# A change to a kernel

A Trainium2 kernel in raw Bass. Each change is traced through the code before it is run; then its result is given, and at the end why.

## The inputs

The reference program's inputs, by name, type and shape:

~~~text
L0_attn_x: float32 [8, 256, 128]
L0_attn_Wq: float32 [128, 128]
L0_attn_bq: float32 [128]
L0_attn_Wk: float32 [128, 128]
L0_attn_bk: float32 [128]
L0_attn_Wv: float32 [128, 128]
L0_attn_bv: float32 [128]
L0_attn_Wo: float32 [128, 128]
L0_attn_bo: float32 [128]
L0_ffn_gate_w: float32 [16, 128]
L0_ffn_w1: float32 [16, 128, 512]
L0_ffn_w2: float32 [16, 512, 128]
L1_attn_Wq: float32 [128, 128]
L1_attn_bq: float32 [128]
L1_attn_Wk: float32 [128, 128]
L1_attn_bk: float32 [128]
L1_attn_Wv: float32 [128, 128]
L1_attn_bv: float32 [128]
L1_attn_Wo: float32 [128, 128]
L1_attn_bo: float32 [128]
L1_ffn_W1: float32 [128, 512]
L1_ffn_b1: float32 [512]
L1_ffn_W2: float32 [512, 128]
L1_ffn_b2: float32 [128]
~~~

## The kernel

This version passes the check below. Parts that the changes do not touch are left out, as marked.

~~~python
from contextlib import ExitStack
import concourse.bass as bass
from concourse import mybir
F32 = mybir.dt.float32
BF16 = mybir.dt.bfloat16
U32 = mybir.dt.uint32
ALU = mybir.AluOpType
ACT = mybir.ActivationFunctionType
AX_X = mybir.AxisListType.X
P = 128
BATCH, SEQ, DM = 8, 256, 128
HEADS = 16
HD = DM // HEADS
HV = HD + 1
TILES = BATCH * SEQ // P
TOKENS = TILES * P
CH = 4
CHUNKS = TILES // CH
CT = CH * P
KT = SEQ // P
GROUPS = 4
JH = HEADS // GROUPS
ITERS = BATCH * GROUPS
VW = JH * HV
TOPU = 27
ROUNDS = 4
MASKED = 1024.0
SCALE = HD ** -0.5
EPS = 1e-5
NEG = -3.0e38
EXPERTS, HID = 16, 512
HC = HID // P
CAP = 160
CAPH = CAP // 2
SLOTS = EXPERTS * CAP
RING = 8
XB = 4
ER = TILES * EXPERTS
PARTS = 3
STACK = PARTS * PARTS * HD
def build(nc, x, w0, bqk0, bv0, bo0, gate, w1, w2, w5, bqk1, bv1, bo1, ffw1, ffb1, ffw2, ffb2,
          ident_d, neg_ident_d, hmask_d, cos_d, sin_d, triu_d, rev_d, spill_d, out):
    with ExitStack() as ctx:
        def sb(name, shape, dt=F32):
            return ctx.enter_context(nc.sbuf_tensor(name, shape, dt))
        def sem(name):
            return ctx.enter_context(nc.semaphore(name))
        def pair(name):
            return [sem(f"{name}0"), sem(f"{name}1")]
        dispatched = nc.dram_tensor("dispatched", (SLOTS + TOKENS, DM), F32, kind="Internal").ap()
        parts_d = nc.dram_tensor("parts_d", (BATCH, 2, PARTS, HD, HEADS * SEQ), BF16, kind="Internal").ap()
        expert_out = nc.dram_tensor("expert_out", (SLOTS, DM), F32, kind="Internal").ap()
        ident = sb("ident", [P, P])
        neg_half = sb("neg_half", [P, TILES])
        warm = sb("warm", [P, 1])
        hmask = sb("hmask", [P, HEADS])
        wqkvo = [sb("wqkvo0", [P, 4, DM]), sb("wqkvo1", [P, 6, DM])]
        bqk = [sb("bqk0_sb", [P, 2]), sb("bqk1_sb", [P, 4])]
        bv_b = [sb("bv0_sb", [P, DM]), sb("bv1_sb", [P, DM])]
        bo_b = [sb("bo0_sb", [P, DM]), sb("bo1_sb", [P, DM])]
        cos_t = sb("cos_t", [P, CT])
        sin_t = sb("sin_t", [P, CT])
        gate_sb = sb("gate_sb", [P, EXPERTS])
        triu = sb("triu", [P, P])
        zero_rows = sb("zero_rows", [P, DM])
        triu_b = sb("triu_b", [P, P], BF16)
        ones_b = sb("ones_b", [P, P], BF16)
        rev = sb("rev", [P, TILES, EXPERTS])
        spill = sb("spill", [P, TILES])
        ffw1_sb = sb("ffw1_sb", [P, HID])
        ffw2_sb = sb("ffw2_sb", [P, HC, DM])
        ffb1_sb = sb("ffb1_sb", [P, HC])
        ffb2_b = sb("ffb2_b", [P, DM])
        ring = sb("ring", [P, 2, RING * HID])
        w1_ring = ring[:, 0, :].rearrange("p (r h) -> p r h", r=RING)
        w2_ring = ring[:, 1, :].rearrange("p (r c d) -> p r c d", r=RING, c=HC)
        stack = ring[:].rearrange("p a n -> p (a n)").bitcast(BF16).rearrange("p (r n) -> p r n", n=SEQ)
        x_sb = sb("x_sb", [P, TILES, DM])
        xn_all = sb("xn_all", [P, TILES, DM])
        stats = sb("stats", [P, TILES, 6])
        ln_mv = sb("ln_mv", [P, TILES, 2])
        ln_ve = sb("ln_ve", [P, TILES])
        ln_rstd = sb("ln_rstd", [P, TILES])
        rowsT = sb("rowsT", [P, 2, CT])
        rope_t = sb("rope_t", [P, 2, 2, CT])
        qk_all = sb("qk_all", [P, 2, TOKENS])
        q_st = sb("q_st", [P, JH, SEQ])
        v_all = sb("v_all", [P, TILES, GROUPS, VW])
        v_st = sb("v_st", [P, KT, JH, 32])
        ot_sb = sb("ot_sb", [P, SEQ])
        top = sb("top", [P, 2, 4, 8 * ROUNDS])
        peak = sb("peak", [P, 2, 4])
        rest = sb("rest", [P, 4, SEQ])
        mask = sb("mask", [P, 2, 4, SEQ])
        k_st = sb("k_st", [P, JH, SEQ])
        neg_ident = sb("neg_ident", [P, P])
        row_max = sb("row_max", [P, 4, 2])
        negm = sb("negm", [P, 2, 4])
        s_sb = sb("s_sb", [P, 2, 4, SEQ])
        e_sb = sb("e_sb", [P, 2, 4, SEQ])
        pt_sb = sb("pt_sb", [P, 2, 2, KT, SEQ])
        recip = sb("recip", [P, KT, JH])
        hT = sb("hT", [P, 2, HC, CT])
        rope = [e_sb[:].rearrange("p a b n -> p (a b n)").rearrange("p (i j n) -> p i j n", i=2, j=2), rope_t]
        parts = [hT[:, s].rearrange("p c n -> p (c n)").bitcast(BF16).rearrange("p (a i n) -> p a i n", i=2, n=CT) for s in range(2)]
        left = s_sb[:, 0].rearrange("p u n -> p (u n)").rearrange("p (i n) -> p i n", i=2)
        logits = sb("logits", [P, TILES, EXPERTS])
        rt = sb("rt", [P, 4, TILES, EXPERTS])
        mask_b = sb("mask_b", [P, TILES, EXPERTS], BF16)
        rs = sb("rs", [P, 9, TILES])
        slot_idx = sb("slot_idx", [P, TILES], U32)
        back_idx = sb("back_idx", [P, TILES], U32)
        xg = sb("xg", [CAPH, 2, XB * 2, DM])
        y_sb = sb("y_sb", [CAPH, RING, 2, DM])
        ehT = sb("ehT", [P, 2, HC, CAP])
        xeT = sb("xeT", [P, 2, CAP])
        yT = sb("yT", [P, 2, CAP])
        ps = ctx.enter_context(nc.psum_tensor("ps", [P, 8, 512], F32))
        x_in = [sem(f"x_in{c}") for c in range(CHUNKS)]
        consts_in, late_in, route_in, ff_in = sem("consts_in"), sem("late_in"), sem("route_in"), sem("ff_in")
        setup_done = sem("setup_done")
        setup_dve = sem("setup_dve")
        stats_done = sem("stats_done")
        ln_step = sem("ln_step")
        rstd_done = sem("rstd_done")
        normed = sem("normed")
        bias_added = sem("bias_added")
        rows_T = sem("rows_T")
        rowsT_saved = sem("rowsT_saved")
        proj_done = pair("proj_done")
        q_saved, k_saved, v_saved = pair("q_saved"), pair("k_saved"), pair("v_saved")
        rope_in = sem("rope_in")
        rope_step_q, rope_step_k = sem("rope_step_q"), sem("rope_step_k")
        q_staged, v_staged = sem("q_staged"), pair("v_staged")
        scores_done = pair("scores_done")
        k_staged = sem("k_staged")
        top_step = sem("top_step")
        peak_done, tops_done, mask_go = sem("peak_done"), sem("tops_done"), sem("mask_go")
        masked = sem("masked")
        max_done = sem("max_done")
        neg_done = sem("neg_done")
        exp_done = sem("exp_done")
        scores_saved = sem("scores_saved")
        probs_T = pair("probs_T")
        pt_done = pair("pt_done")
        pt_done_v = sem("pt_done_v")
        pv_done = pair("pv_done")
        ot_saved = pair("ot_saved")
        ctx_T = pair("ctx_T")
        recip_done, ctx_done = pair("recip_done"), pair("ctx_done")
        out_done, res_done = pair("out_done"), pair("res_done")
        logits_done, logits_saved = sem("logits_done"), sem("logits_saved")
        rstep = sem("rstep")
        gate_exp = sem("gate_exp")
        mask_done = sem("mask_done")
        cum_done = sem("cum_done")
        slots_ready = sem("slots_ready")
        zeroed = sem("zeroed")
        scattered = sem("scattered")
        xg_in = [sem(f"xg_in{s}") for s in range(2)]
        w_in = [sem(f"w_in{r}") for r in range(RING)]
        w_again = [sem(f"w_again{r}") for r in range(RING)]
        xe_T, xeT_done = sem("xe_T"), sem("xeT_done")
        eh_done, relu_done = sem("eh_done"), sem("relu_done")
        ey_done, yT_saved = sem("ey_done"), sem("yT_saved")
        y_turned, y_saved = sem("y_turned"), sem("y_saved")
        y_out = sem("y_out")
        gathered = [sem(f"gathered{c}") for c in range(CHUNKS)]
        moe_added = sem("moe_added")
        h_done, h_saved_a, h_saved_v = sem("h_done"), sem("h_saved_a"), sem("h_saved_v")
        ff_done, added = sem("ff_done"), sem("added")
        part_made, left_made, parts_out, stack_zeroed, stack_in = (sem(n) for n in (
            "part_made", "left_made", "parts_out", "stack_zeroed", "stack_in"))
        stored = sem("stored")
        block = ctx.enter_context(nc.Block())
        ps_q, ps_k, ps_v, ps_qr, ps_kr = (ps[:, i, :] for i in range(2, 7))
        ps_down = ps[:, 3, :]
        def ps_T(m):
            return ps[:, m % 2, :]
        def ps_qkv0(c):
            own, other = c % 2, 1 - c % 2
            return [ps[:, i, :] for i in ((2, 3, 4) if c == 0 else (other, own, other))]
        def ps_out(L):
            return ps[:, 2 if L else 1, :]
        ps_logits = ps[:, 0, 0:CH * EXPERTS]
        ps_scores0 = ps[:, 2:4, :].rearrange("p a (b n) -> p (a b) n", b=KT)
        def ps_scores(hp):
            return ps[:, 2 * hp:2 * hp + 2, :].rearrange("p a (b n) -> p (a b) n", b=KT)
        ps_o = ps[:, 6, 0:SEQ]
        ps_ctx = ps[:, 7, 0:SEQ]
        def staggered(a, b):
            order = [(a, 0), (a, 1)] + [e for c in range(2, CHUNKS) for e in ((a, c), (b, c - 2))]
            return order + [(b, CHUNKS - 2), (b, CHUNKS - 1)]
        IN0 = [("qkv0", c) for c in range(CHUNKS)]
        OUT0 = [e for c in range(CHUNKS) for e in (("out0", c), ("gates", c))]
        IN1 = [("qkv1", c) for c in range(CHUNKS)]
        OUT1 = staggered("out1", "mlp")
        AT = {e: m for m, e in enumerate(IN0 + OUT0 + IN1 + OUT1)}
        LEAD = 3
        OUT_LAG = 3
        OUT_AT = [(c + 1) * ITERS // CHUNKS - 1 + OUT_LAG for c in range(CHUNKS - 1)]
        LOOPS = list(zip([LEAD] + [i + 2 for i in OUT_AT], OUT_AT + [ITERS - 1]))
        NORMS = {"qkv0": 0, "gates": 1, "qkv1": 2, "mlp": 3}
        def mask_unit(engine, hp, u):
            engine.tensor_scalar(mask[:, hp, u, :], s_sb[:, hp, u, :], top[:, hp, u, TOPU - 1:TOPU], peak[:, hp, u:u + 1],
                                 ALU.is_lt, ALU.add).then_inc(masked, 1)
        def rotate(engine, queue, c, j, step, done):
            r = rope[c % 2]
            queue.wait_ge(rope_in, 4 * c + 2 * j + 2)
            for i, f in enumerate((cos_t, sin_t)):
                engine.tensor_tensor(r[:, i, j, :], r[:, i, j, :], f[:], ALU.mult).then_inc(step, 1)
            queue.wait_ge(step, 2 * c + 2)
            engine.tensor_tensor(qk_all[:, j, c * CT:(c + 1) * CT], r[:, 0, j, :], r[:, 1, j, :], ALU.add).then_inc(done, 1)
        @block.sync
        def _(sp):
            rows = x.rearrange("b (t p) d -> p (b t) d", p=P)
            for c in range(CHUNKS):
                sp.dma_start(x_sb[:, c * CH:(c + 1) * CH, :], rows[:, c * CH:(c + 1) * CH, :]).then_inc(x_in[c], 16)
            for dst, src in ((ident[:], ident_d), (neg_ident[:], neg_ident_d), (hmask[:], hmask_d), (wqkvo[0][:], w0), (bqk[0][:], bqk0),
                             (bv_b[0][:], bv0.partition_broadcast(P)), (bo_b[0][:], bo0.partition_broadcast(P))):
                sp.dma_start(dst, src).then_inc(consts_in, 16)
            for dst, src in ((wqkvo[1][:], w5), (bqk[1][:], bqk1), (bv_b[1][:], bv1.partition_broadcast(P)),
                             (bo_b[1][:], bo1.partition_broadcast(P)), (cos_t[:], cos_d), (sin_t[:], sin_d)):
                sp.dma_start(dst, src).then_inc(late_in, 16)
            for dst, src in ((gate_sb[:], gate), (triu[:], triu_d), (rev[:], rev_d), (spill[:], spill_d)):
                sp.dma_start(dst, src).then_inc(route_in, 16)
            for dst, src in ((ffw1_sb[:], ffw1), (ffw2_sb[:], ffw2.rearrange("(c p) d -> p c d", p=P)),
                             (ffb1_sb[:], ffb1), (ffb2_b[:], ffb2.partition_broadcast(P))):
                sp.dma_start(dst, src).then_inc(ff_in, 16)
            for r in range(RING):
                sp.dma_start(w1_ring[:, r], w1[r]).then_inc(w_in[r], 16)
                sp.dma_start(w2_ring[:, r], w2[r].rearrange("(c p) d -> p c d", p=P)).then_inc(w_in[r], 16)
            sp.wait_ge(setup_dve, 2)
            sp.dma_start(dispatched[0:SLOTS, :].rearrange("(a p) d -> p a d", p=P), zero_rows[:].unsqueeze(1).to_broadcast([P, SLOTS // P, DM])).then_inc(zeroed, 16)
            sp.wait_ge(scattered, 16 * TILES)
            def load_rows(i, s):
                e0 = i * RING + s * XB
                sp.dma_start(xg[:, s], dispatched[bass.ds(e0 * CAP, XB * CAP), :].rearrange("(a p) d -> p a d", p=CAPH))\
                    .then_inc(xg_in[s], 16)
            def store_rows(i, r):
                e = i * RING + r
                sp.wait_ge(y_saved, i * RING + r + 1)
                sp.dma_start(expert_out[bass.ds(e * CAP, CAP), :].rearrange("(a p) d -> p a d", p=CAPH), y_sb[:, r])\
                    .then_inc(y_out, 16)
            load_rows(0, 0)
            load_rows(0, 1)
            for r in range(RING):
                store_rows(0, r)
                if r % XB == XB - 1:
                    load_rows(1, r // XB)
            for r in range(RING):
                store_rows(1, r)
            sp.wait_ge(stack_zeroed, 2 * RING)
            for c in range(CHUNKS):
                sp.wait_ge(part_made, PARTS * (c + 1))
                for b in (2 * c, 2 * c + 1):
                    for a in range(PARTS):
                        for i in range(2):
                            sp.dma_start(parts_d[b, i, a].rearrange("d (h t) -> h d t", h=HEADS),
                                         parts[c % 2][:, a, i, b % 2 * SEQ:(b % 2 + 1) * SEQ]).then_inc(parts_out, 16)
                    sp.wait_ge(parts_out, 16 * 2 * PARTS * (b + 1))
                    if b >= 2:
                        sp.wait_ge(scores_done[1], 2 * GROUPS * (b - 1))
                    if b:
                        sp.wait_ge(stack_in, 16 * 4 * b)
                    rows = b % 2 * 2 * HEADS
                    for a in range(PARTS):
                        sp.dma_start(stack[a * STACK // PARTS:(a + 1) * STACK // PARTS, rows:rows + HEADS, :],
                                     parts_d[b, 0, a].unsqueeze(0).to_broadcast([PARTS, HD, HEADS * SEQ])).then_inc(stack_in, 16)
                    sp.dma_start(stack[0:STACK, rows + HEADS:rows + 2 * HEADS, :],
                                 parts_d[b, 1].rearrange("a d n -> (a d) n").unsqueeze(0).to_broadcast([PARTS, PARTS * HD, HEADS * SEQ]))\
                        .then_inc(stack_in, 16)
            with sp.Fori(0, CHUNKS) as c:
                sp.wait_ge(added, c + 1)
                sp.dma_start(out.rearrange("b (t p) d -> p (b t) d", p=P)[:, bass.ds(c * CH, CH), :],
                             x_sb[:, bass.ds(c * CH, CH), :]).then_inc(stored, 16)
            sp.wait_ge(stored, 16 * CHUNKS)
        @block.gpsimd
        def _(pool):
            nc.gpsimd.memset(neg_half[:], -0.5).then_inc(setup_done, 1)
            nc.gpsimd.memset(v_st[:], 0.0).then_inc(setup_done, 1)
            nc.gpsimd.memset(v_all[:], 1.0).then_inc(setup_done, 1)
            def rstd(n, c):
                pool.wait_ge(ln_step, (CH + 1) * (n * CHUNKS + c + 1))
                if n == 0 and c == 0:
                    pool.wait_ge(setup_done, 1)
                cs = slice(c * CH, (c + 1) * CH)
                nc.gpsimd.tensor_tensor(ln_rstd[:, cs], ln_ve[:, cs], neg_half[:, cs], ALU.pow).then_inc(rstd_done, 1)
            def add_bias(n, c, bias):
                pool.wait_ge(normed, CH * (n * CHUNKS + c + 1))
                xs = x_sb[:, c * CH:(c + 1) * CH, :]
                nc.gpsimd.tensor_tensor(xs, xs, bias[:].unsqueeze(1).to_broadcast([P, CH, DM]), ALU.add).then_inc(bias_added, 1)
            def spread(dst, i, it, hp):
                b, g = it // GROUPS, it % GROUPS
                src = qk_all[:, i, bass.ds(b * SEQ, SEQ)].unsqueeze(1).to_broadcast([P, 2, SEQ])
                m = hmask[:, bass.ds(g * JH + 2 * hp, 2)].unsqueeze(2).to_broadcast([P, 2, SEQ])
                return nc.gpsimd.tensor_tensor(dst[:, 2 * hp:2 * hp + 2, :], src, m, ALU.mult)
            def stage_q(it, hp):
                if it is not first:
                    pool.wait_ge(scores_done[0], 2 * it + hp - 1)
                spread(q_st, 0, it, hp).then_inc(q_staged, 1)
            def leave(c, a):
                pool.wait_ge(part_made, PARTS * c + a + 1)
                whole = qk_all[:, :, c * CT:(c + 1) * CT] if a == 0 else left
                nc.gpsimd.tensor_tensor(left, whole, parts[c % 2][:, a], ALU.subtract).then_inc(left_made, 1)
            def stage_k(it, hp):
                if it is not first:
                    pool.wait_ge(probs_T[0], 2 * (2 * it + hp - 1))
                spread(k_st, 1, it, hp).then_inc(k_staged, 1)
            def masks(it, hp):
                n = 2 * it + hp
                pool.wait_ge(peak_done, n + 1)
                if it is not first:
                    pool.wait_ge(probs_T[0], 2 * (n - 1))
                pool.wait_ge(tops_done, 4 * n + 4)
                pool.sem_inc(mask_go, 1)
                for u in range(4):
                    mask_unit(nc.gpsimd, hp, u)
            def stage_v(L, it):
                b, g = it // GROUPS, it % GROUPS
                if it is not first:
                    pool.wait_ge(pv_done[L], 2 * it)
                nc.gpsimd.tensor_copy(
                    v_st[:, :, :, 0:HV],
                    v_all[:, bass.ds(b * KT, KT), bass.ds(g, 1), :].rearrange("p t a (j d) -> p t (a j) d", d=HV),
                ).then_inc(v_staged[L], 1)
            first = 0
            def serve0():
                pool.wait_ge(q_saved[0], 1)
                def half(it, hp, values, following):
                    if following is not None:
                        stage_q(following, hp)
                    stage_k(it, hp)
                    if values is not None and hp == 0:
                        stage_v(0, values)
                    masks(it, hp)
                def step(it):
                    half(it, 0, it - 1, it + 1)
                    half(it, 1, it - 1, it + 1)
                stage_q(first, 0)
                stage_q(first, 1)
                pool.wait_ge(k_saved[0], 1)
                pool.wait_ge(v_saved[0], CH)
                pool.wait_ge(setup_done, 3)
                for it in range(LEAD):
                    for hp in range(2):
                        n = 2 * it + hp
                        half(it, hp, it - 1 if it else None, it + 1)
                        if n + 2 < CHUNKS:
                            rstd(0, n + 2)
                        if n < CHUNKS:
                            add_bias(0, n, bo_b[0])
                pool.wait_ge(q_saved[0], CHUNKS)
                pool.wait_ge(k_saved[0], CHUNKS)
                pool.wait_ge(v_saved[0], TILES)
                for c, (start, end) in enumerate(LOOPS):
                    with pool.Fori(start, end) as it:
                        step(it)
                    if c < len(OUT_AT):
                        step(end)
                        step(end + 1)
                        rstd(1, c)
                half(ITERS - 1, 0, ITERS - 2, None)
                stage_k(ITERS - 1, 1)
                stage_v(0, ITERS - 1)
            def serve1():
                pool.wait_ge(q_saved[1], CHUNKS)
                pool.wait_ge(v_saved[1], TILES)
                stage_v(1, first)
                done = 2
                for c in range(1, CHUNKS):
                    for a in range(PARTS):
                        stage_v(1, done + a - 1)
                        if a:
                            leave(c, a - 1)
                    end = ITERS if c == CHUNKS - 1 else c * ITERS // CHUNKS
                    for t in range(c - 1, CHUNKS if c == CHUNKS - 1 else c):
                        add_bias(2, t, bo_b[1])
                    with pool.Fori(done + PARTS, end) as it:
                        stage_v(1, it - 1)
                    done = end
                stage_v(1, ITERS - 1)
            rstd(0, 0)
            rstd(0, 1)
            pool.wait_ge(consts_in, 16 * 7)
            serve0()
            rstd(1, CHUNKS - 1)
            pool.wait_ge(zeroed, 16)
            pool.wait_ge(slots_ready, 2)
            for t in range(TILES):
                pool.indirect_dma_start(dispatched[:, :], bass.IndirectOffsetOnAxis(slot_idx[:, t:t + 1], 0),
                                        xn_all[:, t, :], None).then_inc(scattered, 16)
            for r in range(RING):
                pool.wait_ge(ey_done, r + 1)
                pool.dma_start(w1_ring[:, r], w1[RING + r]).then_inc(w_again[r], 16)
                pool.dma_start(w2_ring[:, r], w2[RING + r].rearrange("(c p) d -> p c d", p=P)).then_inc(w_again[r], 16)
            pool.wait_ge(y_out, 16 * EXPERTS)
            pool.wait_ge(scattered, 16 * TILES)
            for c in range(CHUNKS + 1):
                if c < CHUNKS:
                    for t in range(c * CH, (c + 1) * CH):
                        pool.indirect_dma_start(xn_all[:, t, :], None, expert_out[:, :],
                                                bass.IndirectOffsetOnAxis(back_idx[:, t:t + 1], 0)).then_inc(gathered[c], 16)
                if c:
                    rstd(2, c - 1)
            pool.wait_ge(late_in, 16 * 6)
            for c in range(CHUNKS):
                rotate(nc.gpsimd, pool, c, 0, rope_step_q, q_saved[1])
                if c == 0:
                    for a in range(PARTS - 1):
                        leave(0, a)
            serve1()
            pool.wait_ge(ff_in, 16 * 4)
            for c in range(CHUNKS):
                rstd(3, c)
                if c:
                    add_bias(3, c - 1, ffb2_b)
            add_bias(3, CHUNKS - 1, ffb2_b)
        @block.scalar
        def _(act):
            def save_rowsT(use, c):
                m = AT[use, c]
                act.wait_ge(rows_T, m + 1)
                nc.scalar.activation(rowsT[:, m % 2, :], ps_T(m), ACT.Copy).then_inc(rowsT_saved, 1)
            def save_q(c):
                act.wait_ge(proj_done[0], 3 * c + 1)
                nc.scalar.activation(qk_all[:, 0, c * CT:(c + 1) * CT], ps_qkv0(c)[0], ACT.Identity, bias=bqk[0][:, 0:1]).then_inc(q_saved[0], 1)
            def save_rope(c):
                if c >= 2:
                    act.wait_ge(q_saved[1], c - 1)
                    act.wait_ge(k_saved[1], c - 1)
                for n, (i, j, p) in enumerate(((0, 0, ps_q), (1, 0, ps_qr), (0, 1, ps_k), (1, 1, ps_kr))):
                    act.wait_ge(proj_done[1], 5 * c + 1 + n)
                    nc.scalar.activation(rope[c % 2][:, i, j, :], p, ACT.Identity, bias=bqk[1][:, 2 * i + j:2 * i + j + 1]).then_inc(rope_in, 1)
            def part(c, a):
                if a == 0:
                    act.wait_ge(q_saved[1], c + 1)
                    act.wait_ge(k_saved[1], c + 1)
                    if c >= 2:
                        act.wait_ge(parts_out, 16 * 4 * PARTS * (c - 1))
                else:
                    act.wait_ge(left_made, (PARTS - 1) * c + a)
                whole = qk_all[:, :, c * CT:(c + 1) * CT] if a == 0 else left
                nc.scalar.activation(parts[c % 2][:, a], whole, ACT.Copy).then_inc(part_made, 1)
            def save_logits(c):
                act.wait_ge(logits_done, c + 1)
                nc.scalar.activation(logits[:, c * CH:(c + 1) * CH, :], ps_logits.rearrange("p (t e) -> p t e", e=EXPERTS),
                                     ACT.Copy).then_inc(logits_saved, 1)
            def save_hidden(c):
                for i in range(2):
                    act.wait_ge(h_done, HC * c + i + 1)
                    nc.scalar.activation(hT[:, c % 2, i, :], ps[:, 4 + i, :], ACT.Relu, bias=ffb1_sb[:, i:i + 1]).then_inc(h_saved_a, 1)
            def walk(entries):
                for (use, c), following in zip(entries, entries[1:] + [None]):
                    if following:
                        save_rowsT(*following)
                    if use == "mlp":
                        save_hidden(c)
            def exps(it, hp):
                n = 2 * it + hp
                act.wait_ge(neg_done, n + 1)
                if it is not first:
                    act.wait_ge(probs_T[1], 2 * (n - 1))
                src = ps_scores(hp)
                for u in range(4):
                    nc.scalar.activation(e_sb[:, hp, u, :], src[:, u, :], ACT.Exp,
                                         bias=negm[:, hp, u:u + 1], scale=SCALE).then_inc(exp_done, 1)
            def save_scores(it, hp):
                act.wait_ge(scores_done[0], 2 * it + hp + 1)
                if it is not first:
                    act.wait_ge(masked, 4 * (2 * it + hp - 1))
                nc.scalar.activation(s_sb[:, hp], ps_scores0, ACT.Copy).then_inc(scores_saved, 1)
            def top_exps(it, hp):
                n = 2 * it + hp
                for jj in range(2):
                    act.wait_ge(probs_T[0], 2 * n + jj + 1)
                    if it is not first:
                        act.wait_ge(pv_done[0], n - 1)
                    nc.scalar.activation(pt_sb[:, hp, jj].rearrange("p a n -> p (a n)"), ps[:, 4 + jj, :], ACT.Exp, scale=SCALE)\
                        .then_inc(pt_done[0], 1)
            def attention0():
                second = 1
                def first_half(it):
                    save_scores(it, 0)
                    if it is not first:
                        top_exps(it - 1, 0)
                    if it is not first and it is not second:
                        save_ot(0, it - 2)
                def second_half(it):
                    save_scores(it, 1)
                    if it is not first:
                        top_exps(it - 1, 1)
                for n in range(2 * LEAD):
                    (second_half if n % 2 else first_half)(n // 2)
                    if 1 <= n - 1 < CHUNKS:
                        save_rowsT("qkv0", n - 1)
                        save_q(n - 1)
                for c, (start, end) in enumerate(LOOPS):
                    with act.Fori(start, end) as it:
                        first_half(it)
                        second_half(it)
                    first_half(end)
                    second_half(end)
                    if c:
                        save_rowsT("gates", c - 1)
                        save_logits(c - 1)
                    if c < len(OUT_AT):
                        first_half(end + 1)
                        second_half(end + 1)
                        save_rowsT("out0", c)
                top_exps(ITERS - 1, 0)
                save_ot(0, ITERS - 2)
                top_exps(ITERS - 1, 1)
                save_ot(0, ITERS - 1)
            def save_pt(it, hp):
                n = 2 * it + hp
                act.wait_ge(probs_T[1], 2 * n + 1)
                if it is not first:
                    act.wait_ge(pv_done[1], n - 1)
                nc.scalar.activation(pt_sb[:, hp, 0].rearrange("p a n -> p (a n)"), ps[:, 4, :], ACT.Copy).then_inc(pt_done[1], 1)
            def save_ot(L, it):
                act.wait_ge(pv_done[L], 2 * it + 2)
                if it is not first:
                    act.wait_ge(ctx_T[L], it)
                nc.scalar.activation(ot_sb[:], ps_o, ACT.Copy).then_inc(ot_saved[L], 1)
            first = 0
            def attention1():
                def step(it, prev, before_prev):
                    if before_prev is not None:
                        save_ot(1, before_prev)
                    exps(it, 0)
                    if prev is not None:
                        save_pt(prev, 1)
                    exps(it, 1)
                    save_pt(it, 0)
                step(first, None, None)
                step(1, first, None)
                done = 2
                for c in range(1, CHUNKS):
                    for a in range(PARTS):
                        step(done + a, done + a - 1, done + a - 2)
                        part(c, a)
                    end = ITERS if c == CHUNKS - 1 else c * ITERS // CHUNKS
                    with act.Fori(done + PARTS, end) as it:
                        step(it, it - 1, it - 2)
                    done = end
                save_ot(1, ITERS - 2)
                save_rowsT("out1", 0)
                save_pt(ITERS - 1, 1)
                save_rowsT("out1", 1)
                save_ot(1, ITERS - 1)
            act.wait_ge(setup_done, 1)
            nc.scalar.activation(warm[:], neg_half[:, 0:1], ACT.Exp)
            act.wait_ge(consts_in, 16 * 7)
            save_rowsT("qkv0", 0)
            save_q(0)
            attention0()
            save_rowsT("out0", CHUNKS - 1)
            save_rowsT("gates", CHUNKS - 1)
            save_logits(CHUNKS - 1)
            act.wait_ge(rstep, 2)
            nc.scalar.activation(rt[:, 1], rt[:, 0], ACT.Exp).then_inc(gate_exp, 1)
            def save_yT(e):
                act.wait_ge(ey_done, e + 1)
                if e >= 2:
                    act.wait_ge(y_turned, e - 1)
                nc.scalar.activation(yT[:, e % 2, :], ps[:, 6 + e % 2, 2 * DM:2 * DM + CAP], ACT.Copy).then_inc(yT_saved, 1)
            def save_y(e):
                act.wait_ge(y_turned, e + 1)
                if e >= RING:
                    act.wait_ge(y_out, 16 * (e - RING + 1))
                nc.scalar.activation(y_sb[:, e % RING].rearrange("p a d -> p (a d)"),
                                     ps[0:CAPH, 6 + e % 2, 0:2 * DM], ACT.Copy).then_inc(y_saved, 1)
            for e in range(EXPERTS):
                act.wait_ge(xe_T, e + 1)
                if e >= 2:
                    act.wait_ge(eh_done, 2 * (e - 2) + 2)
                nc.scalar.activation(xeT[:, e % 2, :], ps[:, e % 2, 0:CAP], ACT.Copy).then_inc(xeT_done, 1)
                if e >= 2:
                    save_yT(e - 2)
                if e >= 3:
                    save_y(e - 3)
            save_yT(EXPERTS - 2)
            save_y(EXPERTS - 3)
            save_yT(EXPERTS - 1)
            save_y(EXPERTS - 2)
            save_y(EXPERTS - 1)
            act.wait_ge(late_in, 16 * 6)
            save_rowsT("qkv1", 0)
            save_rope(0)
            save_rowsT("qkv1", 1)
            save_rowsT("qkv1", 2)
            part(0, 0)
            save_rope(1)
            part(0, 1)
            save_rowsT("qkv1", 3)
            save_rope(2)
            part(0, 2)
            save_rope(3)
            act.wait_ge(q_saved[1], 3)
            act.wait_ge(k_saved[1], 3)
            attention1()
            act.wait_ge(ff_in, 16 * 4)
            walk(OUT1[1:])
        @block.tensor
        def _(pe):
            first = 0
            def turn_rows(use, c):
                m = AT[use, c]
                if use == "out1":
                    pe.wait_ge(ctx_done[1], (c + 1) * ITERS // CHUNKS)
                if use in NORMS:
                    pe.wait_ge(normed, CH * (NORMS[use] * CHUNKS + c + 1))
                if m >= 2:
                    pe.wait_ge(rowsT_saved, m - 1)
                for t in range(CH):
                    mm = nc.tensor.transpose(ps_T(m)[:, t * P:(t + 1) * P], xn_all[:, c * CH + t, :], ident[:])
                mm.then_inc(rows_T, 1)
            def qkv(L, c, rT, tile):
                w = wqkvo[L]
                if L and c:
                    pe.wait_ge(rope_in, 4 * c)
                    pe.wait_ge(v_saved[1], CH * c)
                q, k, v = (ps_q, ps_k, ps_v) if L else ps_qkv0(c)
                nc.tensor.matmul(q, w[:, 0, :], rT, start=True, stop=True).then_inc(proj_done[L], 1)
                if L == 1:
                    nc.tensor.matmul(ps_qr, w[:, 4, :], rT, start=True, stop=True).then_inc(proj_done[L], 1)
                nc.tensor.matmul(k, w[:, 1, :], rT, start=True, stop=True).then_inc(proj_done[L], 1)
                if L == 1:
                    nc.tensor.matmul(ps_kr, w[:, 5, :], rT, start=True, stop=True).then_inc(proj_done[L], 1)
                if L == 0 and c:
                    pe.wait_ge(q_saved[0], c + 1)
                for t in range(CH):
                    mm = nc.tensor.matmul(v[:, t * P:(t + 1) * P], tile(t), w[:, 2, :], start=True, stop=True)
                mm.then_inc(proj_done[L], 1)
            def project(L, c, tile):
                if L and c:
                    pe.wait_ge(res_done[1], c)
                for t in range(CH):
                    mm = nc.tensor.matmul(ps_out(L)[:, t * P:(t + 1) * P], tile(t), wqkvo[L][:, 3, :], start=True, stop=True)
                mm.then_inc(out_done[L], 1)
            def gates(c, tile):
                for t in range(CH):
                    mm = nc.tensor.matmul(ps_logits[:, t * EXPERTS:(t + 1) * EXPERTS], tile(t), gate_sb[:], start=True, stop=True)
                mm.then_inc(logits_done, 1)
            def beside(use, c):
                if use == "qkv0":
                    pe.wait_ge(k_saved[0], c)
                    pe.wait_ge(v_saved[0], CH * c)
                elif use == "out0":
                    if c:
                        pe.wait_ge(logits_saved, c)
                    pe.wait_ge(ctx_done[0], (c + 1) * ITERS // CHUNKS)
                elif use == "gates":
                    pe.wait_ge(res_done[0], c + 1)
                turn_rows(use, c)
                product(use, c)
            def mlp(c, rT):
                for i in range(HC):
                    if c:
                        pe.wait_ge(h_saved_a if i < 2 else h_saved_v, 2 * c)
                    nc.tensor.matmul(ps[:, 4 + i, :], ffw1_sb[:, i * P:(i + 1) * P], rT, start=True, stop=True).then_inc(h_done, 1)
                if c:
                    mlp_down(c - 1)
                if c == CHUNKS - 1:
                    mlp_down(c)
            def mlp_down(c):
                pe.wait_ge(h_saved_a, 2 * c + 2)
                pe.wait_ge(h_saved_v, 2 * c + 2)
                if c:
                    pe.wait_ge(added, c)
                for t in range(CH):
                    for i in range(HC):
                        mm = nc.tensor.matmul(ps_down[:, t * P:(t + 1) * P], hT[:, c % 2, i, t * P:(t + 1) * P], ffw2_sb[:, i, :],
                                              start=(i == 0), stop=(i == HC - 1))
                mm.then_inc(ff_done, 1)
            def product(use, c):
                m = AT[use, c]
                pe.wait_ge(rowsT_saved, m + 1)
                rT = rowsT[:, m % 2, :]
                def tile(t):
                    return rT[:, t * P:(t + 1) * P]
                if use in ("qkv0", "qkv1"):
                    qkv(int(use[3]), c, rT, tile)
                elif use in ("out0", "out1"):
                    project(int(use[3]), c, tile)
                elif use == "gates":
                    gates(c, tile)
                else:
                    mlp(c, rT)
            def walk(entries):
                for e, following in zip(entries, entries[1:] + [None]):
                    if following:
                        turn_rows(*following)
                    product(*e)
# ... lines 696 to 733 left out
            def turn(it, hp):
                n = 2 * it + hp
                for jj in range(2):
                    pe.wait_ge(exp_done, 4 * n + 2 * jj + 2)
                    if not (it is first and hp == 0):
                        pe.wait_ge(pt_done_v if jj else pt_done[1], n)
                    for kt in range(KT):
                        for qt in range(KT):
                            mm = nc.tensor.transpose(ps[:, 4 + jj, kt * SEQ + qt * P:kt * SEQ + (qt + 1) * P],
                                                     e_sb[:, hp, 2 * jj + qt, kt * P:(kt + 1) * P], ident[:])
                    mm.then_inc(probs_T[1], 1)
# ... lines 745 to 761 left out
            def turn_back(L, it):
                pe.wait_ge(ot_saved[L], it + 1)
                if it is not first:
                    pe.wait_ge(ctx_done[L], it)
                for qt in range(KT):
                    mm = nc.tensor.transpose(ps_ctx[:, qt * P:(qt + 1) * P], ot_sb[:, qt * P:(qt + 1) * P], ident[:])
                mm.then_inc(ctx_T[L], 1)
            def attention0():
                second = 1
                def first_half(it):
                    scores(0, it, 0)
                    masked_scores(it - 1, 0)
                    if it is not second:
                        sum_values(0, it - 2, 1)
                def second_half(it, use=None, c=None):
                    scores(0, it, 1)
                    masked_scores(it - 1, 1)
                    sum_values(0, it - 1, 0)
                    if use:
                        beside(use, c)
                    if it is not second:
                        turn_back(0, it - 2)
# ... lines 784 to 814 left out
                def first_step(it):
                    scores(1, it, 1)
                    turn(it - 1, 1)
                    if it is not second:
                        turn_back(1, it - 2)
                    sum_values(1, it - 1, 0)
                def second_step(it):
                    if it is not last:
                        scores(1, it + 1, 0)
                    if it is not first:
                        sum_values(1, it - 1, 1)
                    turn(it, 0)
# ... lines 827 to 860 left out
            def expert_rows(e):
                s = (e // XB) % 2
                pe.wait_ge(xg_in[s], 16 * (e // RING + 1))
                if e >= 2:
                    pe.wait_ge(xeT_done, e - 1)
                for a in range(2):
                    mm = nc.tensor.transpose(ps[:, e % 2, a * CAPH:(a + 1) * CAPH], xg[:, s, 2 * (e % XB) + a, :], ident[0:CAPH, 0:CAPH])
                mm.then_inc(xe_T, 1)
            def expert_up(e):
                r = e % RING
                pe.wait_ge(w_in[r] if e < RING else w_again[r], 32)
                pe.wait_ge(xeT_done, e + 1)
                if e >= 2:
                    pe.wait_ge(relu_done, 2 * (e - 2) + 2)
                for bank in range(2):
                    for i in range(2):
                        c = 2 * bank + i
                        mm = nc.tensor.matmul(ps[:, 2 + 2 * (e % 2) + bank, i * CAP:(i + 1) * CAP],
                                              w1_ring[:, r, c * P:(c + 1) * P], xeT[:, e % 2, :], start=True, stop=True)
                    mm.then_inc(eh_done, 1)
            def expert_down(e):
                pe.wait_ge(relu_done, 2 * e + 2)
                if e >= 2:
                    pe.wait_ge(y_saved, e - 1)
                for c in range(HC):
                    mm = nc.tensor.matmul(ps[:, 6 + e % 2, 2 * DM:2 * DM + CAP], w2_ring[:, e % RING, c, :], ehT[:, e % 2, c, :],
                                          start=(c == 0), stop=(c == HC - 1))
                mm.then_inc(ey_done, 1)
            def expert_back(e):
                pe.wait_ge(yT_saved, e + 1)
                for a in range(2):
                    mm = nc.tensor.transpose(ps[0:CAPH, 6 + e % 2, a * DM:(a + 1) * DM], yT[:, e % 2, a * CAPH:(a + 1) * CAPH], ident[:])
                mm.then_inc(y_turned, 1)
# ... lines 894 to 924 left out
        def _(dve):
            first = 0
            def row_stats(n, c):
                for t in range(c * CH, (c + 1) * CH):
                    last = nc.vector.bn_stats(stats[:, t, :], x_sb[:, t, :])
                last.then_inc(stats_done, 1)
                dve.wait_ge(stats_done, n * CHUNKS + c + 1)
                for t in range(c * CH, (c + 1) * CH):
                    nc.vector.bn_aggr(ln_mv[:, t, :], stats[:, t, :]).then_inc(ln_step, 1)
                dve.wait_ge(ln_step, (CH + 1) * (n * CHUNKS + c) + CH)
                cs = slice(c * CH, (c + 1) * CH)
                nc.vector.tensor_scalar(ln_ve[:, cs], ln_mv[:, cs, 1], EPS, None, ALU.add).then_inc(ln_step, 1)
            def normalize(n, c):
                dve.wait_ge(rstd_done, n * CHUNKS + c + 1)
                for t in range(c * CH, (c + 1) * CH):
                    nc.vector.tensor_scalar(xn_all[:, t, :], x_sb[:, t, :], ln_mv[:, t, 0:1], ln_rstd[:, t:t + 1],
                                            ALU.subtract, ALU.mult).then_inc(normed, 1)
            def save_v(L, c, count):
                dve.wait_ge(proj_done[L], count)
                v = ps_v if L else ps_qkv0(c)[2]
                for t in range(CH):
                    dst = v_all[:, c * CH + t].rearrange("p g (j d) -> p g j d", d=HV)[:, :, :, 0:HD]
                    nc.vector.tensor_tensor(dst, v[:, t * P:(t + 1) * P].rearrange("p (g j d) -> p g j d", g=GROUPS, j=JH),
                                            bv_b[L][:].rearrange("p (g j d) -> p g j d", g=GROUPS, j=JH), ALU.add).then_inc(v_saved[L], 1)
            def save_kv0(c):
                dve.wait_ge(proj_done[0], 3 * c + 2)
                nc.vector.tensor_scalar(qk_all[:, 1, c * CT:(c + 1) * CT], ps_qkv0(c)[1], bqk[0][:, 1:2], None, ALU.add).then_inc(k_saved[0], 1)
                save_v(0, c, 3 * c + 3)
            def save_kv1(c):
                save_v(1, c, 5 * c + 5)
                rotate(nc.vector, dve, c, 1, rope_step_k, k_saved[1])
# ... lines 956 to 982 left out
            def max_half(it, hp):
                s = ps_scores(hp)
                dve.wait_ge(scores_done[1], 2 * it + hp + 1)
                nc.vector.tensor_reduce(row_max[:, :, hp], s, AX_X, ALU.max).then_inc(max_done, 1)
                dve.wait_ge(max_done, 2 * it + hp + 1)
                nc.vector.tensor_scalar(negm[:, hp, :], row_max[:, :, hp], -SCALE, None, ALU.mult).then_inc(neg_done, 1)
            def reciprocals(L, it):
                dve.wait_ge(ctx_T[L], it + 1)
                v = ps_ctx.rearrange("p (q j d) -> p q j d", q=KT, j=JH)
                nc.vector.reciprocal(recip[:], v[:, :, :, HD]).then_inc(recip_done[L], 1)
            def contexts(L, it):
                b, g = it // GROUPS, it % GROUPS
                v = ps_ctx.rearrange("p (q j d) -> p q j d", q=KT, j=JH)
                dve.wait_ge(recip_done[L], it + 1)
                dst = xn_all[:, bass.ds(b * KT, KT), bass.ds(g * JH * HD, JH * HD)].rearrange("p q (j d) -> p q j d", d=HD)
                nc.vector.tensor_tensor(dst, v[:, :, :, 0:HD], recip[:].unsqueeze(3).to_broadcast([P, KT, JH, HD]), ALU.mult)\
                    .then_inc(ctx_done[L], 1)
# ... lines 1000 to 1009 left out
                def step(it):
                    top_half(it, 0)
                    reciprocals(0, it - OUT_LAG)
                    top_half(it, 1, it - OUT_LAG)
# ... lines 1014 to 1032 left out
            def save_pt(it, hp):
                n = 2 * it + hp
                dve.wait_ge(probs_T[1], 2 * n + 2)
                if it is not first:
                    dve.wait_ge(pv_done[1], n - 1)
                nc.vector.tensor_copy(pt_sb[:, hp, 1].rearrange("p a n -> p (a n)"), ps[:, 5, :]).then_inc(pt_done_v, 1)
# ... lines 1039 to 1058 left out
            def add_attention(L, c):
                dve.wait_ge(bias_added, (L * CHUNKS) + c + 1)
                dve.wait_ge(out_done[L], c + 1)
                xs = x_sb[:, c * CH:(c + 1) * CH, :]
                nc.vector.tensor_tensor(xs, xs, ps_out(L).rearrange("p (t d) -> p t d", d=DM), ALU.add).then_inc(res_done[L], 1)
                dve.wait_ge(res_done[L], c + 1)
                row_stats(2 * L + 1, c)
# ... lines 1066 to 1080 left out
            def step(ins):
                ins.then_inc(rstep, 1)
                steps[0] += 1
                dve.wait_ge(rstep, steps[0])
            def col(a):
                return a.unsqueeze(2).to_broadcast([P, TILES, EXPERTS])
# ... lines 1087 to 1109 left out
            def clear_slot(e):
                dve.wait_ge(ey_done, e + 1)
                for w in (w1_ring, w2_ring):
                    nc.vector.memset(w[STACK // 32 * 32:P, e % RING], 0.0).then_inc(stack_zeroed, 1)
            for e in range(EXPERTS):
                for bank in range(2):
# ... lines 1116 to 1118 left out
                    nc.vector.tensor_scalar(ehT[:, e % 2, 2 * bank:2 * bank + 2, :].rearrange("p c n -> p (c n)"),
                                            ps[:, 2 + 2 * (e % 2) + bank, 0:2 * CAP], 0.0, None, ALU.max).then_inc(relu_done, 1)
                if e >= RING + 2:
                    clear_slot(e - 2)
            clear_slot(EXPERTS - 2)
            clear_slot(EXPERTS - 1)
            def add_moe(c):
                dve.wait_ge(gathered[c], 16 * CH)
                for t in range(c * CH, (c + 1) * CH):
                    nc.vector.scalar_tensor_tensor(out=x_sb[:, t, :], in0=xn_all[:, t, :], scalar=weight[:, t:t + 1], in1=x_sb[:, t, :],
                                                   op0=ALU.mult, op1=ALU.add).then_inc(moe_added, 1)
                dve.wait_ge(moe_added, CH * (c + 1))
                row_stats(2, c)
# ... lines 1132 to 1142 left out
            def save_hidden(c):
                for i in range(2, HC):
                    dve.wait_ge(h_done, HC * c + i + 1)
                    nc.vector.tensor_scalar(hT[:, c % 2, i, :], ps[:, 4 + i, :], ffb1_sb[:, i:i + 1], 0.0, ALU.add, ALU.max).then_inc(h_saved_v, 1)
            def add_mlp(c):
                dve.wait_ge(bias_added, 2 * CHUNKS + c + 1)
                dve.wait_ge(ff_done, c + 1)
                xs = x_sb[:, c * CH:(c + 1) * CH, :]
                nc.vector.tensor_tensor(xs, xs, ps_down.rearrange("p (t d) -> p t d", d=DM), ALU.add).then_inc(added, 1)
# ... lines 1152 to 1160 left out
def kernel(**inputs):
# ... lines 1162 to 1167 left out
    def columns(*rows):
        return np.ascontiguousarray(np.stack(rows, axis=1))
    d = np.arange(DM) % HD
    inv_freq = (f32(1.0) / f32(10000.0) ** (np.arange(0, HD, 2, dtype=f32) / f32(HD))).astype(f32)
    angle = (inv_freq[d % (HD // 2)][:, None] * np.tile(np.arange(SEQ, dtype=f32), CT // SEQ)[None, :]).astype(f32)
# ... lines 1173 to 1202 left out
    args = {k: nc.dram_tensor(f"in_{k}", v.shape, F32, kind="ExternalInput").ap() for k, v in arrays.items()}
    out = nc.dram_tensor("out_0", (BATCH, SEQ, DM), F32, kind="ExternalOutput").ap()
# ... lines 1205 to 1208 left out
~~~

## The check

Each version is built for the chip and then run in the instruction-level simulator with its race detector on. The run must end, and the outputs must be finite and agree with the reference within bounds. A version can fail by a data race, a semaphore race, a deadlock, NaN or inf, wrong values, a read of memory that it has not written, or a refusal by the build. The simulator fills memory that was never written with NaN and refuses most reads of bytes that still belong to an earlier tile.

## Change 1, to the kernel above

~~~diff
--- before.py
+++ after.py
@@ -164,7 +164,7 @@
         eh_done, relu_done = sem("eh_done"), sem("relu_done")
         ey_done, yT_saved = sem("ey_done"), sem("yT_saved")
         y_turned, y_saved = sem("y_turned"), sem("y_saved")
-        y_out = sem("y_out")
+        y_out = [sem(f"y_out{r}") for r in range(RING)]
         gathered = [sem(f"gathered{c}") for c in range(CHUNKS)]
         moe_added = sem("moe_added")
         h_done, h_saved_a, h_saved_v = sem("h_done"), sem("h_saved_a"), sem("h_saved_v")
@@ -241,13 +241,14 @@
                 e = i * RING + r
                 sp.wait_ge(y_saved, i * RING + r + 1)
                 sp.dma_start(expert_out[bass.ds(e * CAP, CAP), :].rearrange("(a p) d -> p a d", p=CAPH), y_sb[:, r])\
-                    .then_inc(y_out, 16)
+                    .then_inc(y_out[r], 16)
             load_rows(0, 0)
             load_rows(0, 1)
             for r in range(RING):
+                if r % XB == XB - 2:
+                    sp.wait_ge(xe_T, r + 2)
+                    load_rows(1, r // XB)
                 store_rows(0, r)
-                if r % XB == XB - 1:
-                    load_rows(1, r // XB)
             for r in range(RING):
                 store_rows(1, r)
             sp.wait_ge(stack_zeroed, 2 * RING)
@@ -394,7 +395,8 @@
                 pool.wait_ge(ey_done, r + 1)
                 pool.dma_start(w1_ring[:, r], w1[RING + r]).then_inc(w_again[r], 16)
                 pool.dma_start(w2_ring[:, r], w2[RING + r].rearrange("(c p) d -> p c d", p=P)).then_inc(w_again[r], 16)
-            pool.wait_ge(y_out, 16 * EXPERTS)
+            for r in range(RING):
+                pool.wait_ge(y_out[r], 16 * EXPERTS // RING)
             pool.wait_ge(scattered, 16 * TILES)
             for c in range(CHUNKS + 1):
                 if c < CHUNKS:
@@ -568,7 +570,7 @@
             def save_y(e):
                 act.wait_ge(y_turned, e + 1)
                 if e >= RING:
-                    act.wait_ge(y_out, 16 * (e - RING + 1))
+                    act.wait_ge(y_out[e % RING], 16)
                 nc.scalar.activation(y_sb[:, e % RING].rearrange("p a d -> p (a d)"),
                                      ps[0:CAPH, 6 + e % 2, 0:2 * DM], ACT.Copy).then_inc(y_saved, 1)
             for e in range(EXPERTS):
~~~

### Trace

1. Hunks in order.
- `y_out = [sem(f"y_out{r}") for r in range(RING)]`: one semaphore becomes eight.
- `store_rows`: the store of `y_sb[:, r]` to `expert_out` increments `y_out[r]`.
- SP loop: `load_rows(1, r // XB)` moves from after `store_rows(0, 3)` and `(0, 7)` to before `store_rows(0, 2)` and `(0, 6)`, behind `sp.wait_ge(xe_T, r + 2)`. This touches `xg[:, s]`, `xg_in[s]` and `xe_T`.
- Pool: one wait for 256 becomes eight waits for `16 * EXPERTS // RING`.
- ACT `save_y`: for `e >= 8` the wait becomes `y_out[e % RING]` at 16.

2. Is there room for the semaphores? The declared names are counted: 4 `x_in` plus 4 inputs is 8; up to `gate_exp` the sum is 66; to `scattered` 71; `xg_in`, `w_in`, `w_again` bring 89; the expert names through `y_saved` bring 97. Eight `y_out` give 105, and the remainder ends at 121. The Trainium skill states 256 per NeuronCore. There is room.

3. Is every user of `y_out` converted? The printed users are `store_rows`, the Pool wait and `save_y`; all three now index. Left out are parts of the PE and DVE code and others; no printed line there suggests a use.

4. Are the counts right? `16 * EXPERTS // RING` is 256 // 8 = 32. Slot r is stored twice: `store_rows(0, r)` and `store_rows(1, r)`, 16 each, so 32. The Pool gather from `expert_out` starts only after all sixteen stores have completed.

5. Does `save_y` still protect `y_sb`? First reuse: e = 8 writes slot 0 after `y_out[0]` reaches 16. Middle: e = 11, slot 3, `y_out[3]` at 16. Last: e = 15, slot 7. Could the second store supply part of those 16? `store_rows(1, r)` waits `y_saved >= 8 + r + 1`, which is incremented by `save_y(8 + r)`, itself behind the wait for 16. The second increments therefore follow the wait, and 16 can mean only the first store. The skill's DMA page warns that two DMAs in flight on one semaphore can satisfy a partial count; here each semaphore has one in flight. The same chain orders Pool's 32 with no ambiguity.

6. Does the earlier load overwrite `xg[:, s]` while PE reads it? At r = 2 SP waits `xe_T >= 4` and then loads into `xg[:, 0]`. Its old readers are `expert_rows(0)` to `(3)`, since `s = (e // XB) % 2`. Each increments `xe_T` on its second transpose; the TensorE page states that matmuls start and complete in program order, so the unsignalled `a = 0` transpose is done too. Count 4 covers e = 3. At r = 6 the wait is for 8 and the target is `xg[:, 1]`, read by e = 4 to 7; count 8 covers e = 7. The two waits are exact.

7. Is `xg_in[s]` raced? `expert_rows(3)` waits for 16 on `xg_in[0]` before its transpose. The second load issues after that transpose completed, so all waits for 16 are past. `expert_rows(8)` waits `16 * (8 // 8 + 1)` = 32, both loads whole. The same holds for s = 1 with e = 7 and e = 12.

8. Can SP's new wait close a cycle? At r = 2 SP has already passed `store_rows(0, 1)`, meaning `y_saved >= 2`. ACT runs `save_y(1)` in its iteration e = 4, after `act.wait_ge(xe_T, 5)`. So 4 is already met. At r = 6, `y_saved >= 6` implies `save_y(5)`, in iteration e = 8, after `xe_T >= 9`; 8 is met. That iteration needs `expert_rows(8)`, hence `load_rows(1, 0)`, which was issued at r = 2. `expert_rows(12)` needs `load_rows(1, 1)`, issued once y_saved is 6; the e = 8 iteration does not need expert 12. `save_y(8)` in iteration 11 needs only the store issued at r = 0. PE's expert loop order is left out, but these implications rest on ACT's printed order and add no later obstacle than before.

9. Bounds and sources: `load_rows(1, 1)` has e0 = 12, rows 1920 to 2559, inside SLOTS = 2560. `dispatched` is complete, as `sp.wait_ge(scattered, 16 * TILES)` precedes every load. The stores use `y_sb` and `expert_out`, disjoint from the loads, so their reordering on the queue exposes no data conflict between a load and a store.

10. Weighing: no fault was found. The riskiest new access is the DMA write into `xg[:, s]` ahead of `store_rows`; `sp.wait_ge(xe_T, r + 2)` closes it. The per-slot store semaphores remove an ambiguous count. The forecast is that the check passes.

Verdict before the run: it passes the check (chance of passing: 96 in 100).

### Result

The version passed the check.

## Why change 1 passed

A near version failed with a semaphore race:

~~~text
SemaphoreRace: Activation (I-1972) waits for semaphore $197 y_out >= 128, which can be met by SP (I-117) (incremented it to 128) and also by SP (I-131) (incremented it to 240): on hardware the wait may pass after either.
~~~

From that version to this one:

~~~diff
--- before.py
+++ after.py
@@ -165,5 +165,5 @@
         ey_done, yT_saved = sem("ey_done"), sem("yT_saved")
         y_turned, y_saved = sem("y_turned"), sem("y_saved")
-        y_out = sem("y_out")
+        y_out = [sem(f"y_out{r}") for r in range(RING)]
         gathered = [sem(f"gathered{c}") for c in range(CHUNKS)]
         moe_added = sem("moe_added")
@@ -242,12 +242,12 @@
                 sp.wait_ge(y_saved, i * RING + r + 1)
                 sp.dma_start(expert_out[bass.ds(e * CAP, CAP), :].rearrange("(a p) d -> p a d", p=CAPH), y_sb[:, r])\
-                    .then_inc(y_out, 16)
+                    .then_inc(y_out[r], 16)
             load_rows(0, 0)
             load_rows(0, 1)
             for r in range(RING):
-                store_rows(0, r)
                 if r % XB == XB - 2:
                     sp.wait_ge(xe_T, r + 2)
                     load_rows(1, r // XB)
+                store_rows(0, r)
             for r in range(RING):
                 store_rows(1, r)
@@ -396,5 +396,6 @@
                 pool.dma_start(w1_ring[:, r], w1[RING + r]).then_inc(w_again[r], 16)
                 pool.dma_start(w2_ring[:, r], w2[RING + r].rearrange("(c p) d -> p c d", p=P)).then_inc(w_again[r], 16)
-            pool.wait_ge(y_out, 16 * EXPERTS)
+            for r in range(RING):
+                pool.wait_ge(y_out[r], 16 * EXPERTS // RING)
             pool.wait_ge(scattered, 16 * TILES)
             for c in range(CHUNKS + 1):
@@ -570,5 +571,5 @@
                 act.wait_ge(y_turned, e + 1)
                 if e >= RING:
-                    act.wait_ge(y_out, 16 * (e - RING + 1))
+                    act.wait_ge(y_out[e % RING], 16)
                 nc.scalar.activation(y_sb[:, e % RING].rearrange("p a d -> p (a d)"),
                                      ps[0:CAPH, 6 + e % 2, 0:2 * DM], ACT.Copy).then_inc(y_saved, 1)
~~~

The easiest place to break was reuse of `y_sb`: `save_y(15)` may overwrite slot 7 only after `store_rows(0, 7)` has finished.

The near version waited `16 * (e - RING + 1)`, which is 128 for e = 15. Its message names that value: SP (I-117) brings `y_out` to 128, and SP (I-131) to 240, the fifteenth store. That store needs only `y_saved` at 15, so it may be in flight beside the eighth.

Now `act.wait_ge(y_out[e % RING], 16)` can be met only by the first store of that slot. `store_rows(1, r)` waits for `y_saved` 8 + r + 1, raised by the `save_y` behind that wait.

The shared count also stood in the passing kernel. There `load_rows(1, 1)` followed `store_rows(0, 7)` on SP, and expert 15 needs that load's 32 on `xg_in[1]`: each SDMA engine's increment for the load lands only after that engine's earlier writes, the first eight stores' increments included, so by `save_y(15)` all 128 had landed. The near version issued the load after `store_rows(0, 6)`, ahead of the eighth store.

The rule is the message's. The Trainium skill's DMA page agrees: two DMAs in flight on one semaphore can fill each other's count. The near version's overwrite on a chip is not run.

The trace in hindsight. The forecast was right. Step 5 decided it: "The second increments therefore follow the wait" is what makes 16 on `y_out[r]` unambiguous. Recounted: 121 semaphores in all, 32 per slot at Pool, `xe_T` 4 and 8, rows 1920 to 2559 all agree. Step 3 leaned partly on left-out lines for further users of `y_out`, and step 8 left PE's loop order open; the pass settles both for the simulator. The trace did not show what protected the shared count before the loads moved.

To carry over. When a DMA load is moved ahead of stores that share one counting semaphore, check whether the load's completion was showing that those stores' increments had landed. If so, check that each increment a wait does not count is ordered after that wait or after the increments it counts, for instance with one semaphore per slot.
